# A change to a kernel

A Trainium2 kernel in raw Bass. Each change is traced through the code before it is run; then its result is given, and at the end why.

## The inputs

From the reference program:

~~~python
kernel_name = 'mk_flamingo_gated_d1_seqx_r4_4e5f4d'
~~~

The reference program's inputs, by name, type and shape:

~~~text
x: float32 [8, 256, 512]
ctx_2048: float32 [8, 256, 512]
mask_BxS2_bk0: bool [8, 256]
g_xattn: float32 [1]
g_ffn: float32 [1]
L0_ffn_w_router: float32 [8, 512]
L0_ffn_w_gate: float32 [8, 192, 512]
L0_ffn_w_up: float32 [8, 192, 512]
L0_ffn_w_down: float32 [8, 512, 192]
~~~

## The kernel

This version passes the check below. Parts that the changes do not touch are left out, as marked.

~~~python
import concourse.bass as bass
from concourse import mybir
from concourse.alu_op_type import AluOpType as ALU
from contextlib import ExitStack, nullcontext
B, S, D = 8, 256, 512
T = B * S
E, I = 8, 192
NTK = 16
NT = 39
NTP = 40
NF = 2 * T // 128
KC = 4
DW = 520
NB = 5
NPAD = 2
ROWS = T + 128 * NPAD
NU = 5 * E
NST = 8
PRE = 15
NXT = 7
EPS = 1e-5
SCALE = float(D) ** -0.5
RB = 6
AHEAD = 12
def flamingo(nc, x, ctxn, ctxt, mask, gates, wr, wgu, wd1, wd2, cst, cstb, out):
    fp32 = mybir.dt.float32
    f32r = mybir.dt.float32r
    bf16 = mybir.dt.bfloat16
    f16 = mybir.dt.float16
    i32 = mybir.dt.int32
    u32 = mybir.dt.uint32
    ACT = mybir.ActivationFunctionType
    AX = mybir.AxisListType
    x2s = nc.dram_tensor("x2s", [ROWS, DW], fp32, kind="Internal").ap()
    ctx = ExitStack()
    with ctx:
        def sb(name, shape, dt=fp32, where=None):
            return (where or ctx).enter_context(nc.sbuf_tensor(name, shape, dt))
        def pb(name):
            return ctx.enter_context(nc.psum_tensor(name, [128, 512], fp32))
        def sem(name):
            return ctx.enter_context(nc.semaphore(name))
        WGh = sb("WGh", [128, E, KC, 2 * I], f32r)
        WGl = sb("WGl", [128, E, KC, 2 * I], f32r)
        WD1h = sb("WD1h", [128, E, D], f32r)
        WD1l = sb("WD1l", [128, E, D], f32r)
        WD2 = sb("WD2", [128, E, D], f32r)
        WGhf = WGh[:].rearrange("p e k c -> p (e k c)")
        WGlf = WGl[:].rearrange("p e k c -> p (e k c)")
        CS = sb("CS", [128, 525])
        ident = CS[:, 0:128]
        io128 = CS[:, 128:256]
        tv = CS[:, 256:272]
        io8 = CS[:, 272:304].rearrange("p (i k e) -> p i k e", i=2, k=2)
        lte = CS[:, 320:336].rearrange("p (a e) -> p a e", a=2)
        lq = CS[:, 336:337]
        eq = CS[:, 337:338]
        rcol = CS[:, 338:339]
        eps2 = CS[:, 340:341]
        mhalf = CS[:, 341:342]
        half = CS[:, 339:340]
        io40 = CS[:, 342:382]
        padr = CS[:, 446:486]
        bit = CS[:, 486:525]
        ones64 = CS[:, 382:446]
        CB = sb("CB", [128, 272], bf16)
        tri = CB[:, 0:128]
        onesb = CB[:, 128:256]
        idb = CB[:, 256:264]
        ebr = CB[:, 264:272]
        WR = sb("WR", [128, KC, E])
        WS = sb("WS", [128, 2, 512])
        rs1 = sb("rs1", [128, 16])
        rs2 = sb("rs2", [128, 16])
        sd1 = sb("sd1", [128, 16])
        nb1 = sb("nb1", [128, 16])
        nb2 = sb("nb2", [128, 16])
# ... lines 78 to 83 left out
        GB = sb("GB", [128, 10])
# ... lines 85 to 87 left out
        MS = sb("MS", [128, NTK, E], bf16)
        IXI = sb("IXI", [128, NTP], i32)
        ER = sb("ER", [1, NTP], i32)
        TF = sb("TF", [1, 39])
        TW = sb("TW", [1, 39])
        TN = sb("TN", [1, 3], i32)
        LN = sb("LN", [1, 2], i32)
# ... lines 95 to 97 left out
        X = sb("X", [128, NXT, DW], where=a)
        CT = sb("CT", [128, 2, KC, S + E], where=a)
        CX = sb("CX", [128, 2, 2, DW], where=a)
        XL = sb("XL", [128, D], where=a)
        XLT = sb("XLT", [128, 2, KC, 128], where=a)
        P = sb("P", [128, 2, S], where=a)
        PT = sb("PT", [128, 2, 2, 128], where=a)
        Y2 = sb("Y2", [128, 2, D], where=a)
        TA = sb("TA", [128, 2, 4, 128], f16, where=a)
        TB = sb("TB", [128, 2, 4, 128], f16, where=a)
        ioh = sb("ioh", [128, 128], f16, where=a)
        Z = sb("Z", [128, DW], where=a)
# ... lines 110 to 114 left out
        va = sb("va", [B, 1], where=a)
        gv = sb("gv", [B, 10], where=a)
        mx = sb("mx", [128, 2, 8], where=a)
        ix = sb("ix", [128, 2, 8], u32, where=a)
        dd = sb("dd", [128, 2, 1], where=a)
        e2 = sb("e2", [128, 2, 1], where=a)
        den = sb("den", [128, 2, 1], where=a)
        cc = sb("cc", [128, 2, 2], where=a)
        OH = sb("OH", [128, 2, 2, E], where=a)
        pc = sb("pc", [128, 2, 2, E], where=a)
        pr = sb("pr", [128, 2, 2, E], where=a)
        sl = sb("sl", [128, 2, 2], where=a)
        Qi = sb("Qi", [128, 2, 2], i32, where=a)
        rr = sb("rr", [128, 2, 2, 2], where=a)
        nti = sb("nti", [128, E], i32, where=a)
        ntf = sb("ntf", [128, E], where=a)
        pn = sb("pn", [128, 2, E], where=a)
        sv = sb("sv", [128, 2], where=a)
        bad = sb("bad", [128, 1], where=a)
        jq = sb("jq", [128, 1], where=a)
        sel = sb("sel", [128, NTP], where=a)
        selE = sb("selE", [128, NTP, E], bf16, where=a)
        eq8 = lte[:, 1, :]
        Tsb = sb("Tsb", [128, 128], where=a)
        zz = P[:, 0, 0:NTP]
        a.close()
        b_ = ExitStack()
        NX = 6
        XG = sb("XG", [128, NX, DW], where=b_)
        XTh = sb("XTh", [128, 2, KC, 128], f32r, where=b_)
        XTl = sb("XTl", [128, 2, KC, 128], f32r, where=b_)
        SG = sb("SG", [128, 2, I], where=b_)
        H = sb("H", [128, 2, 256], where=b_)
        HTh = sb("HTh", [128, 2, 2, 128], f32r, where=b_)
        HTl = sb("HTl", [128, 2, 2, 128], f32r, where=b_)
        EJ = sb("EJ", [128, NTP, E], where=b_)
        cj8 = sb("cj8", [128, 2, E], where=b_)
        cj = sb("cj", [128, 4], where=b_)
        YT = sb("YT", [128, NB, D], where=b_)
        b_.close()
        A0, A1, S0, S1 = [pb(n) for n in ("A0", "A1", "S0", "S1")]
        PV = ctx.enter_context(nc.psum_tensor("PV", [128, 1024], fp32))
        PO, PL = PV[:, 0:512], PV[:, 512:1024]
        PC, PTB = pb("PC"), pb("PTB")
        SC = [S0, S1]
        HV = DW // 2
        V0 = 512 - HV
        CW = PC[:, 16:32]
        WM = PTB[:, 144:152]
        CN = PL[:, 0:8]
        s_c = sem("s_c")
        s_m = sem("s_m")
        s_cb2 = sem("s_cb2")
        s_x = [sem(f"s_xb{i}") for i in range(NXT)]
        s_ct = [sem(f"s_ct{i}") for i in range(2)]
        s_cx = [sem(f"s_cx{i}") for i in range(2)]
        s_ws = [sem(f"s_ws{i}") for i in range(NST)]
        s_z = sem("s_z")
        s_zd = sem("s_zd")
        s_d = sem("s_d")
        s_gt = sem("s_gt")
        s_gv = sem("s_gv")
        s_gb = sem("s_gb")
        s_gbc = sem("s_gbc")
        s_mb = sem("s_mb")
        s_st1 = sem("s_st1")
        s_rs1 = sem("s_rs1")
        s_xl = sem("s_xl")
        s_nb1 = sem("s_nb1")
        s_nb2 = sem("s_nb2")
        s_t1 = sem("s_t1")
        s_xt = sem("s_xt")
        s_sc = sem("s_sc")
        s_mx = sem("s_mx")
        s_ex = sem("s_ex")
        s_tp = sem("s_tp")
        s_pt = sem("s_pt")
        s_pv = sem("s_pv")
        s_x2 = sem("s_x2")
        s_st2 = sem("s_st2")
        s_rs2 = sem("s_rs2")
        s_y2 = sem("s_y2")
        s_ioh = sem("s_ioh")
        s_sd1 = sem("s_sd1")
        s_sw = sem("s_sw")
        s_wm = sem("s_wm")
        s_xw = sem("s_xw")
        s_wrc = sem("s_wrc")
        s_cwp = sem("s_cwp")
        s_cw = sem("s_cw")
        s_lc = sem("s_lc")
        s_dd = sem("s_dd")
        s_e2 = sem("s_e2")
        s_ms = sem("s_ms")
        s_rn = sem("s_rn")
        s_ms0 = sem("s_ms0")
        s_cum = sem("s_cum")
        s_cr = sem("s_cr")
        s_cb = sem("s_cb")
        s_oh = sem("s_oh")
        s_tab = sem("s_tab")
        s_wh = sem("s_wh")
        s_wl = sem("s_wl")
        s_wd = sem("s_wd")
        s_so = [sem(f"s_so{i}") for i in range(4)]
        s_sy = [sem(f"s_sy{i}") for i in range(2)]
        s_scb = sem("s_scb")
        s_cnt = sem("s_cnt")
        s_tsb = sem("s_tsb")
        s_sel = sem("s_sel")
        s_ixp = sem("s_ixp")
        s_ixi = sem("s_ixi")
        s_erp = sem("s_erp")
        s_er = sem("s_er")
        s_tn = sem("s_tn")
        s_ln = sem("s_ln")
        s_ejp = sem("s_ejp")
        s_ej = sem("s_ej")
        s_g = [sem(f"s_g{i}") for i in range(NX)]
        s_tx = sem("s_tx")
        s_xh = sem("s_xh")
        s_xlo = sem("s_xlo")
        s_gu = sem("s_gu")
        s_sg = sem("s_sg")
        s_h = sem("s_h")
        s_th = sem("s_th")
        s_hh = sem("s_hh")
        s_hl = sem("s_hl")
        s_dn = sem("s_dn")
        s_cj = sem("s_cj")
        s_y = sem("s_y")
        s_add = [sem(f"s_add{i}") for i in range(NB)]
        block = ctx.enter_context(nc.Block())
        def part(u):
            return u // 5, u % 5
        def wunit(u):
            e, n = part(u)
            if n < 3:
                c = slice(1536 * e + 512 * n, 1536 * e + 512 * n + 512)
                return wgu[3 * e + n], WGlf[:, c].bitcast(fp32), WGhf[:, c], WGlf[:, c]
            if n == 4:
                return wd2[e], WS[:, e % 2, :], WD2[:, e, :], WD2[64:128, e, :]
            return wd1[e], WD1l[:, e, :].bitcast(fp32), WD1h[:, e, :], WD1l[:, e, :]
        def units(s):
            return [s - 1] if 1 <= s <= PRE else []
        def due(e):
            return 6 + 5 * (e - PRE // 5)
        def split(u):
            return (s_wl, u + 1) if u < PRE else (s_wd, u - PRE + 1)
        STEPS = NTK + 5
        def tiles_of(eng):
            eng.wait_ge(s_ln, 1)
            return eng.value_load(LN[0:1, 0:1], min_val=NF, max_val=NT)
        def crowded(eng):
            return eng.value_load(LN[0:1, 1:2], min_val=0, max_val=1)
        def lives(eng, n, j):
            return eng.If(n > j) if j >= NF else nullcontext()
        @block.sync
        def _(sp):
            def loadx(k):
                if k >= NXT:
                    sp.wait_ge(s_so[(k - NXT) % 4], 16 * ((k - NXT) // 4 + 1))
                    sp.wait_ge(s_y2, k - NXT + 1)
                sp.dma_start(X[:, k % NXT, 0:D], x[k // 2][:, k % 2, :]).then_inc(s_x[k % NXT], 16)
            def loadct(b):
                if b >= 2:
                    sp.wait_ge(s_sc, 2 * (b - 1))
                sp.dma_start(CT[:, b % 2, :, 0:S], ctxt[b]).then_inc(s_ct[b % 2], 16)
            def loadcx(b):
                if b >= 2:
                    sp.wait_ge(s_pv, 2 * (b - 1))
                sp.dma_start(CX[:, b % 2, :, 0:D], ctxn[b]).then_inc(s_cx[b % 2], 16)
            def rows(to, k):
                return to[k // 2 * S:(k // 2 + 1) * S, :].rearrange("(p i) d -> p i d", i=2)[:, k % 2, :]
            def loadw(u):
                if u >= NST:
                    sp.wait_ge(s_wh, u - NST + 1)
                if part(u)[1] == 4 and u >= 10:
                    sp.wait_ge(*split(u - 10))
                sp.dma_start(wunit(u)[1], wunit(u)[0]).then_inc(s_ws[u % NST], 16)
            loadx(0)
            sp.dma_start(CS[:, :], cst).then_inc(s_c, 16)
            sp.dma_start(mrow[:], mask).then_inc(s_m, 16)
            sp.dma_start(gr[:, :], gates).then_inc(s_m, 16)
            sp.dma_start(CB[:, :], cstb).then_inc(s_cb2, 16)
            sp.dma_start(WR[:, :, :], wr).then_inc(s_cb2, 16)
            loadx(1)
            loadct(0)
            loadcx(0)
            loadx(2)
            loadx(3)
            loadct(1)
            loadcx(1)
            for u in units(1):
                loadw(u)
            for k in range(4, NXT):
                loadx(k)
            sp.wait_ge(s_z, 1)
            for s in range(STEPS + 2):
                if 3 <= s < 3 + NPAD:
                    r = slice(T + 128 * (s - 3), T + 128 * (s - 2))
                    sp.dma_start(x2s[r, :], Z[:, :]).then_inc(s_zd, 16)
                    sp.dma_start(out[r, :], Z[:, 0:D]).then_inc(s_zd, 16)
                if s % 2 == 1 and 2 <= (s + 1) // 2 < B:
                    loadct((s + 1) // 2)
                if s % 2 == 0 and 2 <= s // 2 < B:
                    loadcx(s // 2)
                if NXT <= s + 3 < NTK:
                    loadx(s + 3)
                for u in units(s + 2):
                    loadw(u)
                if NTK + 1 <= s < NTK + 7:
                    loadw(PRE + s - NTK - 1)
                k = s - 4
                if 0 <= k < NTK:
                    sp.wait_ge(s_y2, k + 1)
                    sp.dma_start(rows(x2s, k)[:, 0:D], Y2[:, k % 2, :]).then_inc(s_sy[k % 2], 16)
                k = s - 3
                if 0 <= k < NTK:
                    sp.wait_ge(s_x2, k + 1)
                    sp.dma_start(rows(out, k), X[:, k % NXT, 0:D]).then_inc(s_so[k % 4], 16)
                if s >= 6 and s % 2 == 0 and (s - 6) // 2 < B:
                    b = (s - 6) // 2
                    sp.wait_ge(s_cb, b + 1)
                    sp.dma_start(x2s[b * S:(b + 1) * S, D:DW].rearrange("(p i) d -> p i d", i=2),
                                 comb[:, 2 * b:2 * b + 2, :]).then_inc(s_scb, 16)
            for u in range(PRE + 6, NU):
                loadw(u)
        @block.gpsimd
        def _(pool):
            pool.memset(Z[:, :], 0.0).then_inc(s_z, 1)
            pool.wait_ge(s_c, 16)
            last = [None]
            def settle():
                if last[0]:
                    pool.wait_ge(*last[0])
            def power(to, mv, k, by, s_out):
                last[0] = (s_out, k + 1)
                pool.tensor_tensor(out=to[:, k:k + 1], in0=mv[:, k, 1:2], in1=by, op=ALU.pow).then_inc(s_out, 1)
            def nbias(mv, k, rs, nb, s_out):
                settle()
                last[0] = (s_out, k + 1)
                pool.tensor_scalar(nb[:, k:k + 1], mv[:, k, 0:1], rs[:, k:k + 1], -1.0, ALU.mult, ALU.mult)\
                    .then_inc(s_out, 1)
            def ln1(k):
                pool.wait_ge(s_st1, k + 1)
                power(rs1, mv1, k, mhalf, s_rs1)
                nbias(mv1, k, rs1, nb1, s_nb1)
                power(sd1, mv1, k, half, s_sd1)
            def ln2(k):
                pool.wait_ge(s_st2, k + 1)
                power(rs2, mv2, k, mhalf, s_rs2)
                nbias(mv2, k, rs2, nb2, s_nb2)
            def lo(u):
                pool.wait_ge(s_wh, u + 1)
                _, raw, hi, low = wunit(u)
                half = part(u)[1] == 4
                p = slice(64, 128) if half else slice(0, 128)
                if half:
                    settle()
                pool.tensor_tensor(out=low, in0=raw[p], in1=hi[p].bitcast(fp32), op=ALU.subtract).then_inc(s_wl, 1)
                last[0] = (s_wl, u + 1)
                if half:
                    settle()
            ln1(0)
            ln1(1)
            for s in range(STEPS):
                for u in units(s - 1):
                    if s >= 3:
                        pool.wait_ge(s_pv, s - 2)
                    lo(u)
                if 0 <= s - 3 < NTK:
                    ln2(s - 3)
                if s + 2 < NTK:
                    ln1(s + 2)
            pool.wait_ge(s_ixi, 1)
            pool.wait_ge(s_zd, 32 * NPAD)
            pool.wait_ge(s_sy[0], 16 * 8)
            pool.wait_ge(s_sy[1], 16 * 8)
            pool.wait_ge(s_scb, 16 * 8)
            for i in range(4):
                pool.wait_ge(s_so[i], 16 * 4)
            def gather(j):
                if j >= NX:
                    pool.wait_ge(s_tx, j - NX + 1)
                    pool.wait_ge(s_cj, j - NX + 1)
                pool.indirect_dma_start(out=XG[:, j % NX, :], out_offset=None, in_=x2s,
                                        in_offset=bass.IndirectOffsetOnAxis(ap=IXI[:, j:j + 1], axis=0))\
                    .then_inc(s_g[j % NX], 16)
            def landed(n):
                for i in range(NB):
                    if (n + NB - 1 - i) // NB:
                        pool.wait_ge(s_add[i], 16 * ((n + NB - 1 - i) // NB))
            def fence(j):
                with pool.If((turns[(j - 1) // 13] & (1 << (j - 1) % 13)) != 0):
                    landed(j)
# ... lines 411 to 421 left out
                                            in_=YT[:, j % NB, :], in_offset=None, compute_op=ALU.add)\
                        .then_inc(s_add[j % NB], 16)
                    if j + NX < NT:
                        gather(j + NX)
            landed(NF)
            for j in range(NF, NT):
                with lives(pool, live, j):
                    pool.wait_ge(s_add[j % NB], 16 * (j // NB + 1))
            for j in range(NT - NX, NT):
                with lives(pool, live, j - NX):
                    pool.wait_ge(s_g[j % NX], 16 * (j // NX + 1))
        @block.scalar
        def _(act):
            act.wait_ge(s_m, 32)
            act.activation(gt[:, :], gr[:, :], ACT.Tanh).then_inc(s_gt, 1)
            def ev1(k):
                act.wait_ge(s_t1, k + 1)
                if k >= 2:
                    act.wait_ge(s_sc, k - 1)
                act.activation(XLT[:, k % 2, :, :], A0[:, :].rearrange("p (k c) -> p k c", k=KC), ACT.Copy,
                               scale=SCALE).then_inc(s_xt, 1)
            def exp(k):
                act.wait_ge(s_mx, k + 1)
                if k >= 2:
                    act.wait_ge(s_tp, k - 1)
                act.activation(P[:, k % 2, :], SC[k % 2][:, 0:S], ACT.Exp, bias=nmx[:, k:k + 1], scale=1.0,
                               accum_out=rsum[:, k:k + 1]).then_inc(s_ex, 1)
                act.wait_ge(s_sd1, k + 1)
                if k >= NXT:
                    act.wait_ge(s_lc, (k - NXT) // 2 + 1)
                act.activation(X[:, k % NXT, D:DW], SC[k % 2][:, S:S + E], ACT.Copy, scale=sd1[:, k:k + 1])\
                    .then_inc(s_xw, 1)
            def evp(k):
                act.wait_ge(s_tp, k + 1)
                if k == 0:
                    act.wait_ge(s_gbc, 1)
                if k >= 2:
                    act.wait_ge(s_pv, k - 1)
                act.activation(PT[:, k % 2, :, :], A1[:, 0:256].rearrange("p (k c) -> p k c", k=2),
                               ACT.Copy, scale=GB[:, k // 2:k // 2 + 1]).then_inc(s_pt, 1)
            def xln(k):
                act.wait_ge(s_nb1, k + 1)
                if k:
                    act.wait_ge(s_t1, k)
                act.activation(XL[:, :], X[:, k % NXT, 0:D], ACT.Identity, bias=nb1[:, k:k + 1],
                               scale=rs1[:, k:k + 1]).then_inc(s_xl, 1)
            def x2ln(k):
                act.wait_ge(s_nb2, k + 1)
                if k >= 2:
                    act.wait_ge(s_sy[k % 2], 16 * (k // 2))
                act.activation(Y2[:, k % 2, :], X[:, k % NXT, 0:D], ACT.Identity, bias=nb2[:, k:k + 1],
                               scale=rs2[:, k:k + 1]).then_inc(s_y2, 1)
            def cwcopy(b):
                act.wait_ge(s_cwp, b + 1)
                act.activation(CX[:, b % 2, :, D:DW], CW.rearrange("p (i e) -> p i e", i=2), ACT.Copy,
                               scale=SCALE).then_inc(s_cw, 1)
            def hi(u):
                act.wait_ge(s_ws[u % NST], 16 * (u // NST + 1))
                act.activation(wunit(u)[2], wunit(u)[1], ACT.Copy).then_inc(s_wh, 1)
            xln(0)
            for s in range(STEPS):
                if s < NTK:
                    ev1(s)
                if s + 1 < NTK:
                    xln(s + 1)
                if s % 2 == 1 and s // 2 < B:
                    cwcopy(s // 2)
                if 0 <= s - 2 < NTK:
                    evp(s - 2)
                if 0 <= s - 3 < NTK - 1:
                    x2ln(s - 3)
                if 0 <= s - 1 < NTK:
                    exp(s - 1)
                if s >= 4 and s % 2 == 0 and (s - 4) // 2 < B:
                    b = (s - 4) // 2
                    act.wait_ge(s_dd, b + 1)
                    if b:
                        act.wait_ge(s_cb, b)
                    act.wait_ge(s_rs2, 2 * b + 2)
                    for i in range(2):
                        act.activation(e2[:, i, :], dd[:, i, :], ACT.Exp, scale=rs2[:, 2 * b + i:2 * b + i + 1])\
                            .then_inc(s_e2, 1)
                if s == NTK + 2:
                    x2ln(NTK - 1)
                for u in units(s):
                    hi(u)
            act.activation(rsum[:, 0:1], rinv[:, 0:1], ACT.Silu)
            act.wait_ge(s_ejp, 1)
            act.wait_ge(s_ixi, 1)
            act.activation(EJ[:, :, :], PL[:, 0:NTP * E].rearrange("p (j e) -> p j e", e=E), ACT.Copy,
                           scale=GB[:, 8:9])\
                .then_inc(s_ej, 1)
            def xhi(j):
                act.wait_ge(s_tx, j + 1)
                if j >= 2:
                    act.wait_ge(s_gu, j - 1)
                act.activation(XTh[:, j % 2, :, :], (A0, A1)[j % 2][:, :].rearrange("p (k c) -> p k c", k=KC),
                               ACT.Copy).then_inc(s_xh, 1)
            def silu(j):
                act.wait_ge(s_gu, j + 1)
                if j >= 2:
                    act.wait_ge(s_h, j - 1)
                act.activation(SG[:, j % 2, :], SC[j % 2][:, 0:I], ACT.Silu).then_inc(s_sg, 1)
            def hhi(j):
                act.wait_ge(s_th, j + 1)
                if j >= 2:
                    act.wait_ge(s_dn, j - 1)
                act.activation(HTh[:, j % 2, :, :], (PC, PTB)[j % 2][:, 0:256].rearrange("p (k c) -> p k c", k=2),
                               ACT.Copy).then_inc(s_hh, 1)
            def yev(j):
                act.wait_ge(s_dn, j + 1)
                act.wait_ge(s_cj, j + 1)
                if j >= NB:
                    act.wait_ge(s_add[j % NB], 16 * (j // NB))
                act.activation(YT[:, j % NB, :], (PO, PL)[j % 2][:, :], ACT.Copy, scale=cj[:, j % 4:j % 4 + 1])\
                    .then_inc(s_y, 1)
            xhi(0)
            live, crowd = tiles_of(act), crowded(act)
            with act.If(crowd != 0):
                for u in range(PRE, NU):
                    hi(u)
            for j in range(NT):
                with lives(act, live, j):
# ... lines 545 to 549 left out
                    hhi(j)
                    if PRE + j < NU:
                        with act.If(crowd == 0):
                            hi(PRE + j)
            for j in range(NF, NT + 1):
                with act.If(live == j):
                    yev(j - 1)
        @block.vector
        def _(dve):
            chain = [0]
            def link(ins):
                chain[0] += 1
                ins.then_inc(s_d, 1)
                dve.wait_ge(s_d, chain[0])
# ... lines 564 to 566 left out
            def mark(ins):
                chain[0] += 1
                ins.then_inc(s_d, 1)
                return chain[0]
            def need(n):
                dve.wait_ge(s_d, n)
            def stats(src, mv, k, s_out):
                n = mark(dve.bn_stats(st[:, k % 2, :], src))
                yield
                need(n)
                n = mark(dve.bn_aggr(mv[:, k, :], st[:, k % 2, :]))
                yield
                need(n)
                dve.tensor_scalar(mv[:, k, 1:2], mv[:, k, 1:2], EPS, None, ALU.add).then_inc(s_out, 1)
                yield
            def st1(k):
                dve.wait_ge(s_x[k % NXT], 16 * (k // NXT + 1))
                yield from stats(X[:, k % NXT, 0:D], mv1, k, s_st1)
            def rowmax(k):
                dve.wait_ge(s_sc, k + 1)
                dve.reduce_max(nmx[:, k:k + 1], SC[k % 2][:, 0:S], AX.X, negate=True).then_inc(s_mx, 1)
                yield
            done, scaled = {}, {}
            def norm(k):
                if k == 0:
                    dve.wait_ge(s_gb, 1)
                    dve.tensor_copy(GB[:, :], A1[:, 0:10]).then_inc(s_gbc, 1)
                dve.wait_ge(s_ex, k + 1)
                done[k] = mark(dve.reciprocal(rinv[:, k:k + 1], rsum[:, k:k + 1]))
                yield
            def x2(k):
                need(done[k])
                dve.wait_ge(s_pv, k + 1)
                dve.wait_ge(s_xw, k + 1)
                xt = X[:, k % NXT, :]
                dve.scalar_tensor_tensor(out=xt, in0=PV[:, V0:V0 + DW], scalar=rinv[:, k:k + 1], in1=xt,
                                         op0=ALU.mult, op1=ALU.add).then_inc(s_x2, 1)
                yield
                dve.wait_ge(s_x2, k + 1)
                yield from stats(xt[:, 0:D], mv2, k, s_st2)
            def logits(b, i):
                return X[:, (2 * b + i) % NXT, D:DW]
            def top2(b):
                dve.wait_ge(s_x2, 2 * b + 2)
                for i in range(2):
                    n = mark(dve.max(out=mx[:, i, :], in_=logits(b, i)))
                    yield
                need(n)
                for i in range(2):
                    last = dve.max_index(out=ix[:, i, :], in_max=mx[:, i, :], in_values=logits(b, i))
                    if i == 0:
                        yield
                last.then_inc(s_lc, 1)
                yield
            def gap(b):
                if b:
                    dve.wait_ge(s_e2, 2 * b)
                dve.tensor_tensor(dd[:, :, :], mx[:, :, 1:2], mx[:, :, 0:1], ALU.subtract).then_inc(s_dd, 1)
                yield
            def ranks(b):
                dve.wait_ge(s_lc, b + 1)
                n = mark(dve.tensor_tensor(OH[:, :, :, :], io8,
                                           ix[:, :, 0:2].unsqueeze(3).to_broadcast([128, 2, 2, E]), ALU.is_equal))
                yield
                need(n)
                dve.tensor_tensor(MS[:, 2 * b:2 * b + 2, :], OH[:, :, 0, :], OH[:, :, 1, :], ALU.add).then_inc(s_ms, 1)
                yield
                if b == RB - 1:
                    dve.wait_ge(s_ms, RB)
                    n = mark(dve.reduce_sum(Rf[:, :], MS[:, 0:2 * RB, :].rearrange("p t e -> p e t"), AX.X))
                    yield
                    need(n)
                    dve.tensor_copy(Rn[:, :], Rf[:, :]).then_inc(s_rn, 1)
                    yield
            def slots(b):
# ... lines 642 to 656 left out
                if b >= 2:
                    dve.wait_ge(s_tab, b - 1)
                else:
                    dve.wait_ge(s_ioh, 1)
                dve.tensor_tensor(TA[:, b % 2, :, :], ioh[:, :].unsqueeze(1).to_broadcast([128, 4, 128]),
# ... lines 662 to 665 left out
            def hits(b):
                need(scaled[b])
                for i in range(2):
                    for k in range(2):
                        dve.tensor_scalar(TB[:, b % 2, 2 * i + k, :], ioh[:, :], rr[:, b % 2, i, k:k + 1],
                                          tv[:, 2 * b + i:2 * b + i + 1], ALU.is_equal, ALU.mult).then_inc(s_oh, 1)
                        yield
# ... lines 673 to 701 left out
                need(n)
                n = mark(dve.reduce_sum(sv[:, :], pn[:, :, :], AX.X))
                yield
                need(n)
                n = mark(dve.tensor_scalar(bad[:, :], sv[:, 1:2], lq, 1000.0, ALU.is_le, ALU.mult))
                yield
                need(n)
                n = mark(dve.scalar_tensor_tensor(out=jq[:, :], in0=sv[:, 0:1], scalar=lq, in1=bad[:, :],
                                                  op0=ALU.add, op1=ALU.add))
                yield
                need(n)
                dve.tensor_scalar(sel[:, :], io40, jq[:, 0:1], None, ALU.is_equal).then_inc(s_sel, 1)
                yield
            def braid(p, q):
                for _ in p:
                    next(q, None)
                    yield
                yield from q
            def queue(*parts):
                for p in parts:
                    yield from p
            for _ in st1(0):
                pass
            dve.wait_ge(s_c, 16)
            dve.tensor_copy(ioh[:, :], io128).then_inc(s_ioh, 1)
            dve.wait_ge(s_m, 32)
            link(dve.tensor_scalar(mbf, mrow[:, :], 1e30, -1e30, ALU.mult, ALU.add))
            link(dve.tensor_reduce(va[:, :], mrow[:, :], AX.X, ALU.max))
            dve.tensor_scalar(mb[0:B, 0:S], mbf, va[:, 0:1], None, ALU.mult).then_inc(s_mb, 1)
            dve.wait_ge(s_gt, 1)
            link(dve.tensor_scalar(gv[:, 0:8], ident[0:B, 0:B], va[:, 0:1], gt[:, 0:1], ALU.mult, ALU.mult))
            dve.tensor_scalar(gv[:, 8:9], ident[0:B, 0:1], gt[:, 1:2], None, ALU.mult).then_inc(s_gv, 1)
            for _ in st1(1):
                pass
            dve.wait_ge(s_wm, 1)
            link(dve.scalar_tensor_tensor(out=WR[:, :, :], in0=WM.unsqueeze(1).to_broadcast([128, KC, E]),
                                          scalar=-1.0 / D, in1=WR[:, :, :], op0=ALU.mult, op1=ALU.add))
            for i in range(2):
                dve.tensor_scalar(CT[:, i, :, S:S + E], WR[:, :, :], 1.0 / SCALE, None, ALU.mult).then_inc(s_wrc, 1)
            def run(*parts):
                for _ in queue(*parts):
                    pass
            for s in range(2 * B):
                main, side, after = [], [], []
                if 0 <= s - 3 < NTK:
                    main.append(x2(s - 3))
                if s + 2 < NTK:
                    main.append(st1(s + 2))
                if s >= 5 and s % 2 == 1:
                    side.append(coefs((s - 5) // 2))
                    after.append(slots((s - 5) // 2))
                if s >= 6 and s % 2 == 0:
                    side.append(hits((s - 6) // 2))
                if s >= 4 and s % 2 == 0:
                    side.append(top2((s - 4) // 2))
                    after.append(ranks((s - 4) // 2))
                    after.append(gap((s - 4) // 2))
                if s >= 1:
                    after.append(norm(s - 1))
                run(braid(queue(*main), queue(*side)))
                if s >= 1:
                    run(rowmax(s - 1))
                run(*after)
            run(braid(x2(NTK - 3), top2(B - 2)))
            run(rowmax(NTK - 1), ranks(B - 2), gap(B - 2), hits(B - 3), norm(NTK - 1))
            run(braid(x2(NTK - 2), slots(B - 2)), coefs(B - 2))
            last = x2(NTK - 1)
            next(last)
            run(top2(B - 1), ranks(B - 1))
            next(last)
            run(braid(slots(B - 1), queue(last, gap(B - 1), hits(B - 2))))
            run(braid(hits(B - 1), queue(coefs(B - 1), tiles())))
            dve.wait_ge(s_tab, B)
            dve.tensor_copy(Tsb[:, :], PTB[:, 0:128]).then_inc(s_sel, 1)
            dve.wait_ge(s_sel, 1)
            dve.tensor_tensor(selE[:, :, :], sel[:, :].unsqueeze(2).to_broadcast([128, NTP, E]),
                              eq8.unsqueeze(1).to_broadcast([128, NTP, E]), ALU.mult).then_inc(s_sel, 1)
            dve.wait_ge(s_ixp, 1)
            link(dve.scalar_tensor_tensor(out=zz, in0=PC[:, 0:NTP], scalar=0.0, in1=padr, op0=ALU.is_equal,
                                          op1=ALU.mult))
            dve.scalar_tensor_tensor(out=IXI[:, :], in0=PC[:, 0:NTP], scalar=float(T), in1=zz,
                                     op0=ALU.add, op1=ALU.add).then_inc(s_ixi, 1)
            dve.wait_ge(s_erp, 1)
            dve.tensor_copy(ER[:, :], PO[0:1, 0:NTP]).then_inc(s_er, 1)
            dve.wait_ge(s_er, 1)
            link(dve.tensor_tensor(TF[:, :], ER[:, 1:40], ER[:, 0:39], ALU.not_equal))
            link(dve.tensor_tensor(TW[:, :], TF[:, :], bit[0:1, :], ALU.mult))
            link(dve.reduce_sum(TF[:, 0:3], TW[:, :].rearrange("p (g b) -> p g b", g=3), AX.X))
            dve.tensor_copy(TN[:, :], TF[:, 0:3]).then_inc(s_tn, 1)
            dve.reduce_sum(lnf[:, 0:1], ntf[0:1, :], AX.X)
            link(dve.tensor_tensor(lat[:, :], ER[:, due(PRE // 5) - 1:due(E - 1):5], io40[0:1, PRE // 5:E], ALU.is_ge))
            link(dve.reduce_max(lnf[:, 1:2], lat[:, :], AX.X))
            dve.tensor_copy(LN[:, :], lnf[:, :]).then_inc(s_ln, 1)
            dve.wait_ge(s_ej, 1)
            def xlo(j):
                dve.wait_ge(s_xh, j + 1)
                dve.tensor_tensor(XTl[:, j % 2, :, :], (A0, A1)[j % 2][:, :].rearrange("p (k c) -> p k c", k=KC),
                                  XTh[:, j % 2, :, :].bitcast(fp32), ALU.subtract).then_inc(s_xlo, 1)
            def mul(j):
                dve.wait_ge(s_sg, j + 1)
                if j >= 2:
                    dve.wait_ge(s_th, j - 1)
                dve.tensor_tensor(H[:, j % 2, 0:I], SG[:, j % 2, :], SC[j % 2][:, I:2 * I], ALU.mult)
                dve.tensor_tensor(H[:, j % 2, I:256], SG[:, j % 2, 128:I], SC[j % 2][:, I + 128:2 * I], ALU.mult)\
                    .then_inc(s_h, 1)
            def hlo(j):
                dve.wait_ge(s_hh, j + 1)
                dve.tensor_tensor(HTl[:, j % 2, :, :],
                                  (PC, PTB)[j % 2][:, 0:256].rearrange("p (k c) -> p k c", k=2),
                                  HTh[:, j % 2, :, :].bitcast(fp32), ALU.subtract).then_inc(s_hl, 1)
            def coef(j):
                if j >= 4:
                    dve.wait_ge(s_y, j - 3)
                link(dve.tensor_tensor(cj8[:, j % 2, :], XG[:, j % NX, D:DW], EJ[:, j, :], ALU.mult))
                dve.reduce_sum(cj[:, j % 4:j % 4 + 1], cj8[:, j % 2, :], AX.X).then_inc(s_cj, 1)
            def lo(u):
                dve.wait_ge(s_wh, u + 1)
                _, raw, hi, low = wunit(u)
                p = slice(64, 128) if part(u)[1] == 4 else slice(0, 128)
                dve.tensor_tensor(low, raw[p], hi[p].bitcast(fp32), ALU.subtract).then_inc(s_wd, 1)
            xlo(0)
            live, crowd = tiles_of(dve), crowded(dve)
            with dve.If(crowd != 0):
                for u in range(PRE, NU):
                    lo(u)
            for j in range(NT):
                with lives(dve, live, j):
# ... lines 829 to 833 left out
                    hlo(j)
                    if PRE + j < NU:
                        with dve.If(crowd == 0):
                            lo(PRE + j)
        @block.tensor
        def _(pe):
            def warm(n, m=CB[:, 0:128]):
                for _ in range(n):
                    pe.matmul(S0[:, 0:128], m, m, start=True, stop=True)
            def t1(k):
                pe.wait_ge(s_xl, k + 1)
                if k:
                    pe.wait_ge(s_xt, k)
                for c in range(KC):
                    m = pe.transpose(A0[:, 128 * c:128 * c + 128], XL[:, 128 * c:128 * c + 128], ident)
                m.then_inc(s_t1, 1)
            def tp(k):
                pe.wait_ge(s_ex, k + 1)
                if k:
                    pe.wait_ge(s_pt, k)
                else:
                    pe.wait_ge(s_gbc, 1)
                for c in range(2):
                    m = pe.transpose(A1[:, 128 * c:128 * c + 128],
                                     P[:, k % 2, 128 * c:128 * c + 128], ident)
                m.then_inc(s_tp, 1)
# ... lines 860 to 872 left out
            def pv(k):
                b = k // 2
                pe.wait_ge(s_pt, k + 1)
                pe.wait_ge(s_cx[b % 2], 16 * (b // 2 + 1))
                if k:
                    pe.wait_ge(s_x2, k)
                pe.wait_ge(s_cw, b + 1)
                for h in range(2):
                    for c in range(2):
                        m = pe.matmul(PV[:, V0 + HV * h:V0 + HV * h + HV], PT[:, k % 2, c, :],
                                      CX[:, b % 2, c, HV * h:HV * h + HV], start=(c == 0), stop=(c == 1))
                m.then_inc(s_pv, 1)
            def cxw(b):
                pe.wait_ge(s_ct[b % 2], 16 * (b // 2 + 1))
                if b >= 3:
                    pe.wait_ge(s_cr, b - 2)
                for i in range(2):
                    for c in range(KC):
                        m = pe.matmul(CW[:, E * i:E * i + E], CT[:, b % 2, c, 128 * i:128 * i + 128],
                                      CT[:, b % 2, c, S:S + E], start=(c == 0), stop=(c == KC - 1))
                m.then_inc(s_cwp, 1)
            def cum(b):
# ... lines 895 to 902 left out
                pe.matmul(o, onesb, ebr.unsqueeze(1).to_broadcast([128, 2, E]), start=False, stop=False)
                for t in range(2 * RB if b >= RB else 0, 2 * b):
                    pe.matmul(o, onesb, MS[:, t:t + 1, :].to_broadcast([128, 2, E]), start=False, stop=False)
                if b >= RB:
                    pe.matmul(o, onesb, Rn[:, :].unsqueeze(1).to_broadcast([128, 2, E]), start=False, stop=False)
                pe.matmul(PC[:, 8:16], onesb, MS[:, 2 * b, :], start=False, stop=True).then_inc(s_cum, 1)
            def tab(b):
                for n in range(4):
                    pe.wait_ge(s_oh, 4 * b + n + 1)
                    m = pe.matmul(PTB[:, 0:128], TA[:, b % 2, n, :], TB[:, b % 2, n, :], start=(b == 0 and n == 0),
                                  stop=(b == B - 1 and n == 3))
                m.then_inc(s_tab, 1)
            zeros = MS[:, :, :].rearrange("p t e -> p (t e)")
            pe.wait_ge(s_ms0, 1)
            warm(70, zeros)
            pe.wait_ge(s_c, 16)
            for s in range(STEPS):
                if s < NTK:
                    t1(s)
                if s == 0:
                    pe.wait_ge(s_cb2, 32)
                    for c in range(KC):
                        m = pe.matmul(WM, ones64[:, 0:1].to_broadcast([128, 128]), WR[:, c, :], start=(c == 0),
                                      stop=(c == KC - 1))
                    m.then_inc(s_wm, 1)
                    pe.wait_ge(s_gv, 1)
                    for h in range(2):
                        m = pe.matmul(A1[64 * h:64 * h + 64, 0:10], ones64[0:B, :], gv[:, :], start=True, stop=True)
                    m.then_inc(s_gb, 1)
                    warm(8, zeros)
                if 0 <= s - 2 < NTK:
                    tp(s - 2)
                if s == 1:
                    pe.wait_ge(s_mb, 1)
                    pe.wait_ge(s_wrc, 2)
                if 0 <= s - 1 < NTK:
                    score(s - 1)
                if s == 1:
                    cxw(0)
                if s == NTK + 2:
                    pe.wait_ge(s_pt, NTK)
                    warm(20)
                if s >= 5 and s % 2 == 1 and (s - 5) // 2 < B:
                    cum((s - 5) // 2)
                if s == 2 * B + 3:
                    pe.wait_ge(s_x2, NTK)
                    for t in range(2 * RB, 2 * B):
                        pe.matmul(CN, onesb, MS[:, t, :], start=(t == 2 * RB), stop=False)
                    pe.matmul(CN, onesb, Rn[:, :], start=False, stop=True).then_inc(s_cnt, 1)
                if 0 <= s - 2 < NTK:
                    pv(s - 2)
                if s == 2 * B + 1:
                    tab(B - 3)
                if s == 2 * B + 3:
                    warm(30)
                    tab(B - 2)
                    warm(14)
                    tab(B - 1)
                    pe.wait_ge(s_sel, 1)
                    pe.matmul(PO[0:1, 0:NTP], eq, sel[:, :], start=True, stop=True).then_inc(s_erp, 1)
                if s >= 6 and s % 2 == 0 and (s - 6) // 2 < B - 3:
                    tab((s - 6) // 2)
                if s >= 2 and s % 2 == 0 and s // 2 < B:
                    cxw(s // 2)
            warm(8)
            pe.wait_ge(s_sel, 2)
            pe.matmul(PC[:, 0:NTP], Tsb[:, :], sel[:, :], start=True, stop=True).then_inc(s_ixp, 1)
            pe.wait_ge(s_sel, 3)
            pe.matmul(PL[:, 0:NTP * E], onesb, selE[:, :, :].rearrange("p j e -> p (j e)"), start=True, stop=True)\
                .then_inc(s_ejp, 1)
            warm(66)
            pe.wait_ge(s_er, 1)
            pe.wait_ge(s_wl, PRE)
            pe.wait_ge(s_ixi, 1)
            def expert(j):
                return pe.value_load(ER[0:1, j:j + 1], min_val=0, max_val=E - 1)
            def tx(j):
                pe.wait_ge(s_g[j % NX], 16 * (j // NX + 1))
                if j >= 2:
                    pe.wait_ge(s_xlo, j - 1)
                for c in range(KC):
                    m = pe.transpose((A0, A1)[j % 2][:, 128 * c:128 * c + 128],
                                     XG[:, j % NX, 128 * c:128 * c + 128], ident)
                m.then_inc(s_tx, 1)
            def gu(j, e):
                if j >= 2:
                    pe.wait_ge(s_h, j - 1)
                o = SC[j % 2][:, 0:2 * I]
                pe.wait_ge(s_xh, j + 1)
                for c in range(KC):
                    pe.matmul(o, XTh[:, j % 2, c, :], WGh[:, bass.ds(e, 1), c, :], start=(c == 0), stop=False)
                    pe.matmul(o, XTh[:, j % 2, c, :], WGl[:, bass.ds(e, 1), c, :], start=False, stop=False)
                pe.wait_ge(s_xlo, j + 1)
                for c in range(KC):
                    m = pe.matmul(o, XTl[:, j % 2, c, :], WGh[:, bass.ds(e, 1), c, :], start=False, stop=(c == KC - 1))
                m.then_inc(s_gu, 1)
            def th(j):
                pe.wait_ge(s_h, j + 1)
                if j >= 2:
                    pe.wait_ge(s_hl, j - 1)
                o = (PC, PTB)[j % 2]
                for c in range(2):
                    m = pe.transpose(o[:, 128 * c:128 * c + 128], H[:, j % 2, 128 * c:128 * c + 128], ident)
                m.then_inc(s_th, 1)
            def down(j, e):
                o = (PO, PL)[j % 2][:, :]
                if j >= 2:
                    pe.wait_ge(s_y, j - 1)
                elif j == 1:
                    pe.wait_ge(s_ej, 1)
                pe.wait_ge(s_hh, j + 1)
                pe.matmul(o, HTh[:, j % 2, 0, :], WD1h[:, bass.ds(e, 1), :], start=True, stop=False)
                pe.matmul(o, HTh[:, j % 2, 0, :], WD1l[:, bass.ds(e, 1), :], start=False, stop=False)
                pe.matmul(o, HTh[:, j % 2, 1, :], WD2[:, bass.ds(e, 1), :], start=False, stop=False)
                pe.wait_ge(s_hl, j + 1)
                pe.matmul(o, HTl[:, j % 2, 0, :], WD1h[:, bass.ds(e, 1), :], start=False, stop=False)
                pe.matmul(o, HTl[:, j % 2, 1, :], WD2[:, bass.ds(e, 1), :], start=False, stop=True)\
                    .then_inc(s_dn, 1)
            tx(0)
            warm(10)
            own, live = {0: expert(0)}, None
            for j in range(NT):
                with lives(pe, live, j):
                    if j in [due(e) for e in range(PRE // 5, E)]:
                        pe.wait_ge(s_wd, j - 1)
                    gu(j, own[j])
                    if j + 1 < NF:
                        own[j + 1] = expert(j + 1)
# ... lines 1031 to 1042 left out
def _consts():
# ... lines 1044 to 1050 left out
    c[:, 272:304] = np.tile(np.arange(8), 4)[None, :]
# ... lines 1052 to 1061 left out
    c[:, 486:525] = 2.0 ** (np.arange(39) % 13)[None, :]
    return c
def kernel(**inputs):
    import numpy as np
# ... lines 1066 to 1094 left out
    for name, v in arrays.items():
        feed[f"in_{name}"] = v
        args.append(nc.dram_tensor(f"in_{name}", v.shape, mybir.dt.from_np(v.dtype), kind="ExternalInput").ap())
    args.append(nc.dram_tensor("out_0", (ROWS, D), mybir.dt.float32, kind="ExternalOutput").ap())
    flamingo(nc, *args)
    r = run_bass_kernel_spmd(nc, [feed], core_ids=[0])
    return r.results[0]["out_0"][0:T].reshape(B, S, D)
~~~

## The check

Each version is built for the chip and then run in the instruction-level simulator with its race detector on. The run must end, and the outputs must be finite and agree with the reference within bounds. A version can fail by a data race, a semaphore race, a deadlock, NaN or inf, wrong values, a read of memory that it has not written, or a refusal by the build. The simulator fills memory that was never written with NaN and refuses most reads of bytes that still belong to an earlier tile.

## Change 1, to the kernel above

~~~diff
--- before.py
+++ after.py
@@ -17,6 +17,7 @@
 NU = 5 * E
 NST = 8
 PRE = 15
+WHEN = [3, 4, 5, 6, 6, 7, 8, 9, 10, 10, 11, 12, 13, 14, 15]
 NXT = 7
 EPS = 1e-5
 SCALE = float(D) ** -0.5
@@ -169,6 +170,7 @@
         s_ct = [sem(f"s_ct{i}") for i in range(2)]
         s_cx = [sem(f"s_cx{i}") for i in range(2)]
         s_ws = [sem(f"s_ws{i}") for i in range(NST)]
+        s_wq = [sem(f"s_wq{i}") for i in range(NU - PRE)]
         s_z = sem("s_z")
         s_zd = sem("s_zd")
         s_d = sem("s_d")
@@ -256,11 +258,15 @@
                 return wd2[e], WS[:, e % 2, :], WD2[:, e, :], WD2[64:128, e, :]
             return wd1[e], WD1l[:, e, :].bitcast(fp32), WD1h[:, e, :], WD1l[:, e, :]
         def units(s):
-            return [s - 1] if 1 <= s <= PRE else []
+            return [u for u in range(PRE) if WHEN[u] == s]
         def due(e):
             return 6 + 5 * (e - PRE // 5)
         def split(u):
             return (s_wl, u + 1) if u < PRE else (s_wd, u - PRE + 1)
+        def loaded(u):
+            return (s_ws[u % NST], 16 * (u // NST + 1)) if u < PRE else (s_wq[u - PRE], 16)
+        rest = [u for u in range(PRE, NU) if part(u)[1] < 4]
+        halves = [u for u in range(PRE, NU) if part(u)[1] == 4]
         STEPS = NTK + 5
         def tiles_of(eng):
             eng.wait_ge(s_ln, 1)
@@ -287,11 +293,11 @@
             def rows(to, k):
                 return to[k // 2 * S:(k // 2 + 1) * S, :].rearrange("(p i) d -> p i d", i=2)[:, k % 2, :]
             def loadw(u):
-                if u >= NST:
+                if NST <= u < PRE:
                     sp.wait_ge(s_wh, u - NST + 1)
                 if part(u)[1] == 4 and u >= 10:
                     sp.wait_ge(*split(u - 10))
-                sp.dma_start(wunit(u)[1], wunit(u)[0]).then_inc(s_ws[u % NST], 16)
+                sp.dma_start(wunit(u)[1], wunit(u)[0]).then_inc(loaded(u)[0], 16)
             loadx(0)
             sp.dma_start(CS[:, :], cst).then_inc(s_c, 16)
             sp.dma_start(mrow[:], mask).then_inc(s_m, 16)
@@ -305,8 +311,6 @@
             loadx(3)
             loadct(1)
             loadcx(1)
-            for u in units(1):
-                loadw(u)
             for k in range(4, NXT):
                 loadx(k)
             sp.wait_ge(s_z, 1)
@@ -323,8 +327,10 @@
                     loadx(s + 3)
                 for u in units(s + 2):
                     loadw(u)
-                if NTK + 1 <= s < NTK + 7:
-                    loadw(PRE + s - NTK - 1)
+                for u in rest[2 * (s - 4):2 * (s - 4) + 2] if s >= 4 else []:
+                    loadw(u)
+                if s == 14:
+                    loadw(halves[0])
                 k = s - 4
                 if 0 <= k < NTK:
                     sp.wait_ge(s_y2, k + 1)
@@ -338,7 +344,7 @@
                     sp.wait_ge(s_cb, b + 1)
                     sp.dma_start(x2s[b * S:(b + 1) * S, D:DW].rearrange("(p i) d -> p i d", i=2),
                                  comb[:, 2 * b:2 * b + 2, :]).then_inc(s_scb, 16)
-            for u in range(PRE + 6, NU):
+            for u in halves[1:]:
                 loadw(u)
         @block.gpsimd
         def _(pool):
@@ -476,7 +482,7 @@
                 act.activation(CX[:, b % 2, :, D:DW], CW.rearrange("p (i e) -> p i e", i=2), ACT.Copy,
                                scale=SCALE).then_inc(s_cw, 1)
             def hi(u):
-                act.wait_ge(s_ws[u % NST], 16 * (u // NST + 1))
+                act.wait_ge(*loaded(u))
                 act.activation(wunit(u)[2], wunit(u)[1], ACT.Copy).then_inc(s_wh, 1)
             xln(0)
             for s in range(STEPS):
@@ -756,10 +762,12 @@
                     side.append(top2((s - 4) // 2))
                     after.append(ranks((s - 4) // 2))
                     after.append(gap((s - 4) // 2))
-                if s >= 1:
+                if s >= 4:
                     after.append(norm(s - 1))
+                if 1 <= s < 4:
+                    run(rowmax(s - 1), norm(s - 1))
                 run(braid(queue(*main), queue(*side)))
-                if s >= 1:
+                if s >= 4:
                     run(rowmax(s - 1))
                 run(*after)
             run(braid(x2(NTK - 3), top2(B - 2)))
@@ -970,7 +978,7 @@
             pe.wait_ge(s_sel, 3)
             pe.matmul(PL[:, 0:NTP * E], onesb, selE[:, :, :].rearrange("p j e -> p (j e)"), start=True, stop=True)\
                 .then_inc(s_ejp, 1)
-            warm(66)
+            warm(92)
             pe.wait_ge(s_er, 1)
             pe.wait_ge(s_wl, PRE)
             pe.wait_ge(s_ixi, 1)
~~~

### Trace

**Step 1, inventory.**
- Constants: `WHEN` maps 15 early weight units to steps 3 to 15.
- Semaphores: `s_wq`, 25 new ones.
- `units(s)` follows `WHEN`, which moves the sync loads, the scalar `hi` and the gpsimd `lo`.
- `loaded(u)`, `rest` (20 units) and `halves` (19, 24, 29, 34, 39) are new.
- `loadw`: the `s_wh` wait now covers only 8 <= u < 15. The completion goes to `s_ws` or `s_wq`.
- Sync: the prologue load of `units(1)` is removed; `rest` loads two per step from s=4; `halves[0]` goes at s=14; `halves[1:]` go at the end.
- `hi` waits on `loaded(u)`.
- Vector: for s = 1, 2, 3, `rowmax(s-1)` and `norm(s-1)` move ahead of `main`. From s=4 the old order stays.
- Tensor: `warm(66)` becomes `warm(92)`, more writes of S0 columns 0 to 127.

**Step 2, number of semaphores.** The printed ones come to 3 + 7 + 2 + 2 + 8 + 47 + 4 + 2 + 12 + 6 + 12 + 5 = 110. Adding 25 gives 135. The Trainium skill's overview gives 256 per NeuronCore, of which some are reserved, and the count fits.

**Step 3, early weight ring.** Does `s_ws` stay sound? Unit 0 loads at sync s=1, unit 8 (`WHEN` 10) at s=8 behind `s_wh >= 1`, and unit 14 at s=13 behind `s_wh >= 7` and `split(4)` = (`s_wl`, 5). `hi(0)` has passed its `s_ws[0] >= 16` before unit 8 can add to that semaphore. Unit 7 now has `s_ws[7]` alone, since unit 15 uses `s_wq[0]`. Each waiter has one possible count.

**Step 4, late weights.** What protects their destinations once the `s_wh` wait is gone? Units with n < 4 load straight into their own slices of `WGl` or `WD1l`, which no other printed unit writes. Unit 19 goes to `WS[:, 1, :]` behind (`s_wl`, 10), meaning `lo(9)` is done, and `lo(9)` itself followed `hi(9)`. Unit 24 goes to `WS[:, 0, :]` behind (`s_wl`, 15). Unit 29 waits (`s_wd`, 5), unit 34 (`s_wd`, 10), unit 39 (`s_wd`, 15). Each previous user of the slot is finished. In the crowded branch, `hi(29)` needs load 29, which needs vector `lo(19)`, which needs `s_wh >= 20`; the scalar engine has reached that by then. No cycle shows there.

**Step 5, gpsimd.** `lo(u)` runs at step `WHEN[u] + 1`, so unit 0 at step 4 after `s_pv >= 2`, and unit 14 at step 16 after `s_pv >= 14`. Steps 3 and 4 both hold `units(s-1)`: at step 3 that is `units(2)`, empty. So at gpsimd step 3 the first wait is the one in `ln2(0)`: `pool.wait_ge(s_st2, 1)`.

**Step 6, vector trip s=1.** The order is now `rowmax(0)`, `norm(0)`, `st1(3)`. `norm(0)` waits `s_gb >= 1` (tensor step 0), then `s_ex >= 1`. Scalar step 1 is `ev1(1)`, `xln(2)`, `cwcopy(0)`, `exp(0)`. `xln(2)` needs `nb1` of 2, thus `st1(2)`, which vector s=0 issued. `cwcopy(0)` needs `cxw(0)` in tensor step 1, after `score(0)`. `exp(0)` needs `s_mx >= 1`, supplied by `rowmax(0)`. Nothing before `exp(0)` needs `st1(3)`. The trip proceeds.

**Step 7, vector trip s=2.** `rowmax(1)` needs `score(1)` in tensor step 2, after `t1(2)` and `tp(0)`; both are fed by scalar step 1. `norm(1)` needs `s_ex >= 2`. Scalar step 2 is `ev1(2)`, `xln(3)`, `evp(0)`, `exp(1)`. `xln(3)` needs `st1(3)`, which was issued in trip 1. No `x2ln` is present, because s - 3 is negative. This trip proceeds too, and issues `st1(4)` afterwards.

**Step 8, vector trip s=3.** The new guard `1 <= s < 4` still holds, so the order is `rowmax(2)`, `norm(2)`, then `main` = `x2(0)`, `st1(5)`. The question is whether anything ahead of `exp(2)` on the scalar engine needs `x2(0)`.

`norm(2)` contains `dve.wait_ge(s_ex, k + 1)` with k=2, so `s_ex >= 3`. Only `exp(2)` supplies the third increment, and it sits in scalar step 3. That step's order is:
- `ev1(3)`, `xln(4)`, `cwcopy(1)`, `evp(1)`;
- `if 0 <= s - 3 < NTK - 1: x2ln(s - 3)`, hence `x2ln(0)`;
- `if 0 <= s - 1 < NTK: exp(s - 1)`, hence `exp(2)`.

`x2ln(0)` begins with `act.wait_ge(s_nb2, k + 1)`, so `s_nb2 >= 1`. That increment comes from gpsimd `nbias(mv2, 0, rs2, nb2, s_nb2)` inside `ln2(0)`, which first waits `s_st2 >= 1`. The only first increment of `s_st2` is the end of `stats(xt[:, 0:D], mv2, k, s_st2)` inside `x2(0)`. `x2(0)` is created only at vector s=3 in `main`, after the new `run(rowmax(s - 1), norm(s - 1))`.

The cycle is: vector `norm(2)` → scalar `exp(2)` → behind scalar `x2ln(0)` → gpsimd `ln2(0)` → vector `x2(0)` → behind vector `norm(2)`.

**Step 9, can generators or queues loosen it?** `run` exhausts `rowmax` and then `norm` before `braid` is entered, so the wait is emitted ahead of `x2(0)`. The waits stand in each engine's own instruction stream, and the Trainium skill's PSUM page calls the scalar, vector and gpsimd queues strict FIFO. `exp(2)` cannot pass `x2ln(0)`. In the earlier order `x2(0)` came first in trip 3, so `s_st2` reached 1 before `s_ex >= 3` was asked for. The left-out `score` could only add waits, not supply `s_ex`, `s_nb2` or `s_st2` for the stuck engines.

**Step 10, remaining hunk.** `warm(92)` repeats the same matmul on S0 between the same neighbours and adds no wait or increment. It is reached only after the stall.

**Step 11, weighing.** The weight rescheduling shows no fault in the printed lines. The vector reordering at s=3 closes a four-wait cycle on every schedule, since each link is fixed program order or a semaphore with a single source. The forecast is that the run stops with vector, scalar and gpsimd waiting on one another, before any late weight matters.

Verdict before the run: it deadlocks (chance of passing: 2 in 100).

### Result

The version deadlocked.

~~~text
DeadlockException: Deadlock detected!
simulate(): machine quiescent with 12 timeline(s) still parked — deadlock:
  Core 0: DVE waits for ACT, ACT waits for PL, PL waits for DVE.
  The program has branches, so an instruction said to be still to come may never run.
  Core 0: DVE is stuck at I-2565 (Reciprocal, kernel.py:601): s_ex (Sem164) is 2 and must be >= 3. ACT I-1376 (Activation, kernel.py:453) would add 1, but comes 2 instructions after I-1373, where ACT is stuck; 13 more instructions would add to it.
  Core 0: ACT is stuck at I-1373 (Activation, kernel.py:478): s_nb2 (Sem159) is 0 and must be >= 1. PL I-289 (TensorScalarPtr, kernel.py:363) would add 1, but comes 1 instruction after I-287, where PL is stuck; 15 more instructions would add to it.
  Core 0: PL is stuck at I-287 (TensorTensor, kernel.py:359): s_st2 (Sem169) is 0 and must be >= 1. DVE I-2575 (TensorScalarPtr, kernel.py:586) would ad
~~~

## Trying a fix

Step 8 already found this cycle: `s_ex` is 2 where `norm(2)` needs 3, ACT is held in `x2ln(0)` on `s_nb2`, and PL is held on `s_st2`, which only DVE's `x2(0)` can raise. The message's last line is cut there. Only `norm(2)` must follow `x2(0)`; DVE had already passed `rowmax(2)`.

~~~diff
--- before.py
+++ after.py
@@ -763,8 +763,10 @@
                     after.append(ranks((s - 4) // 2))
                     after.append(gap((s - 4) // 2))
-                if s >= 4:
+                if s >= 3:
                     after.append(norm(s - 1))
                 if 1 <= s < 4:
-                    run(rowmax(s - 1), norm(s - 1))
+                    run(rowmax(s - 1))
+                if 1 <= s < 3:
+                    run(norm(s - 1))
                 run(braid(queue(*main), queue(*side)))
                 if s >= 4:
~~~

Trip 3 becomes `rowmax(2)`, `x2(0)` with `st1(5)`, then `norm(2)`. `x2(0)` needs `pv(0)` and `exp(0)`, both fed before scalar step 3, so `s_st2`, `s_nb2` and then `s_ex` can rise. Each `norm` still runs once. The remaining risk is a weight load exposed only after the stall, likely through a left-out alias or wait; the printed destinations and semaphore counts show none, which makes passing likely. Chance of passing: 87 in 100.

The patched version passed the check.

The run confirms that the deadlock is gone; the patched version was not run on a chip. The patch cures the fault: `x2(0)` is again issued before the wait of `norm(2)`. It gives up the early place of `norm(2)` alone and keeps `rowmax(2)` early. Issuing `exp(2)` ahead of `x2ln(0)` on the scalar engine is another place to mend, untested. The weight hunks passed together, so none is proven alone.

## Why change 1 failed

The deciding rule comes from the code: an engine takes its waits in program order, so a wait must not stand ahead of work that its only source needs. Before the change, `main` ran first in trip 3 and kept that order. The Trainium skill's hang page names unsatisfiable semaphore waits as a usual cause, so a chip would hang too (not run).

The trace in hindsight. The forecast was right, by the real cause, and step 8 decided it. Step 11 is false in "closes a four-wait cycle": the waits are three, on `s_ex`, `s_nb2` and `s_st2`. The semaphore sum of 110, then 135, recounts correctly, as do the weight-unit steps. The result confirms that trips 1 and 2 pass, since `s_ex` reached 2. The weight rescheduling and `warm(92)`, left standing by the repair, went through the check in the patched version. The left-out `score` carried no weight in the finding.

To carry over. When a consumer's wait is moved ahead of other work in one engine's step, list everything the awaited engine issues before its increment, and check for each moved trip whether any of it needs the work just pushed back, directly or through another engine. A trip in which a pipeline stage begins has waits that the trips before it lack, so trips that pass do not vouch for it.
